# A change to a kernel

A Trainium2 kernel in raw Bass. Each change is traced through the code before it is run; then its result is given, and at the end why.

## The inputs

The reference program's inputs, by name, type and shape:

~~~text
r_price: float32 [2048]
r_x_cat: int32 [26, 2048]
L0_rec_emb_tables: float32 [26, 12500, 64]
L0_rec_Wp: float32 [1, 64]
L0_rec_bp: float32 [64]
L0_rec_W1: float32 [64, 128]
L0_rec_b1: float32 [128]
L0_rec_W2: float32 [128, 64]
L0_rec_b2: float32 [64]
L0_rec_Wt1: float32 [415, 256]
L0_rec_bt1: float32 [256]
L0_rec_Wt2: float32 [256, 1]
L0_rec_bt2: float32 [1]
~~~

## The kernel

This version passes the check below.

~~~python
from contextlib import ExitStack
import concourse.bass as bass
from concourse import mybir
FIELDS, VOCAB, BATCH, D = 26, 12500, 2048, 64
BM1, BM2, TM1 = 128, 64, 256
P = 128
TILES = BATCH // P
SLOTS = FIELDS + 1
PAD = 32
QUAD = 32
GROUP = P // QUAD
HALF = P // 2
GROUPS = HALF // GROUP
ROUNDS = 4
RG = GROUPS // ROUNDS
SLABS = -(-SLOTS // GROUP)
BANK = 512
CHUNKS = [(0, 8), (8, 16), (16, 24), (24, 26)]
WARM2, WARM3 = 1, 1
NPAIR = SLOTS * (SLOTS - 1) // 2
WP, BP, B1, B2, BT1, WT2, BT2 = 0, 1, 2, 3, 4, 6, 8
CONSTS = 9
def rec_kernel(nc, price, x_cat, table, consts, w1, w2, wt1_pairs, wt1_dense, out):
    fp32, i32, u32 = mybir.dt.float32, mybir.dt.int32, mybir.dt.uint32
    ALU, ACT = mybir.AluOpType, mybir.ActivationFunctionType
    with ExitStack() as ctx:
        def sb(name, shape, dt=fp32):
            return ctx.enter_context(nc.sbuf_tensor(name, shape, dt))
        def pb(name, shape):
            return ctx.enter_context(nc.psum_tensor(name, shape, fp32))
        def sem(name):
            return ctx.enter_context(nc.semaphore(name))
        raw_idx = sb("raw_idx", [P, TILES * FIELDS], i32)
        field_base = sb("field_base", [P, TILES * FIELDS], i32)
        wrap = sb("wrap", [P, TILES * FIELDS])
        wrapped = sb("wrapped", [P, TILES * FIELDS])
        clamped = sb("clamped", [P, TILES * FIELDS])
        row_idx = sb("row_idx", [P, (TILES + 1) * FIELDS])
        tile_idx = sb("tile_idx", [P, FIELDS], u32)
        gathered = sb("gathered", [P, FIELDS * D])
        feats = sb("feats", [P, HALF, PAD])
        gram = sb("gram", [P, SLABS * P])
        ident = sb("ident", [P, P])
        price_bc = sb("price_bc", [P, BATCH])
        dense = sb("dense", [D, P])
        hidden = sb("hidden", [BM1, P])
        dense_out = sb("dense_out", [BM2, P])
        top = sb("top", [P, 2 * P])
        scores = sb("scores", [1, BATCH])
        consts_sb = sb("consts_sb", [P, CONSTS])
        w1_sb, w2_sb = sb("w1_sb", [D, BM1]), sb("w2_sb", [BM1, BM2])
        wt1p_sb, wt1d_sb = sb("wt1p_sb", [P, SLABS * TM1]), sb("wt1d_sb", [BM2, TM1])
        def const(col, part=slice(0, P)):
            return consts_sb[part, col:col + 1]
        ps_gram = [pb(f"ps_gram{i}", [P, 2 * BANK]) for i in range(2)]
        ps_trans = [pb(f"ps_trans{i}", [P, BANK]) for i in range(2)]
        ps_mlp = pb("ps_mlp", [P, BANK])
        ps_score = pb("ps_score", [P, BANK])
        ps_top = [ps_mlp[:, 0:P], ps_mlp[:, P:2 * P]]
        ps_hidden = ps_mlp[:, 2 * P:3 * P]
        ps_dense_out = ps_mlp[0:BM2, 3 * P:4 * P]
        idx_loaded = sem("idx_loaded")
        base_made = sem("base_made")
        idx_step = sem("idx_step")
        small_loaded = sem("small_loaded")
        price_loaded = sem("price_loaded")
        pairs_loaded = sem("pairs_loaded")
        ident_zeroed = sem("ident_zeroed")
        ident_made = sem("ident_made")
        feats_zeroed = sem("feats_zeroed")
        tile_idx_set = [sem(f"tile_idx_set{c}") for c in range(len(CHUNKS))]
        chunk_gathered = [sem(f"chunk_gathered{c}") for c in range(len(CHUNKS))]
        chunk_transposed = [sem(f"chunk_transposed{c}") for c in range(len(CHUNKS))]
        trans_evac_dve = sem("trans_evac_dve")
        trans_evac_act = sem("trans_evac_act")
        dense_made = sem("dense_made")
        dense_slot_set = sem("dense_slot_set")
        hidden_summed = sem("hidden_summed")
        hidden_made = sem("hidden_made")
        dense_out_summed = sem("dense_out_summed")
        dense_out_made = sem("dense_out_made")
        gram_done = sem("gram_done")
        gram_evac_dve = sem("gram_evac_dve")
        gram_evac_act = sem("gram_evac_act")
        top_summed = sem("top_summed")
        top_made = sem("top_made")
        score_summed = sem("score_summed")
        score_stored = sem("score_stored")
        out_written = sem("out_written")
        rows = table.rearrange("f v d -> (f v) d")
        NC = len(CHUNKS)
        gram_to = gram[:, :].rearrange("p (j h g s) -> p h g j s", j=SLABS, h=2, g=GROUPS, s=GROUP)
        gram_from = [ps[:, :].rearrange("p (h g s j c) -> p h g s j c", h=2, g=RG, s=GROUP, j=PAD // GROUP, c=GROUP)
                     for ps in ps_gram]
        def evacuate_gram(copy, r, quads):
            last = None
            for s in quads:
                for c in range(GROUP):
                    last = copy(gram_to[QUAD * c:QUAD * (c + 1), :, RG * r:RG * (r + 1), :, s],
                                gram_from[r % 2][QUAD * s:QUAD * (s + 1), :, :, s, 0:SLABS, c])
            return last
        def evacuate_chunk(copy, c, q):
            f0, f1 = CHUNKS[c]
            n = (f1 - f0) // 2
            src = ps_trans[c % 2][:, 0:n * P].rearrange("p (k h b) -> p h b k", k=n, h=2)
            for h in range(2):
                last = copy(feats[D * h:D * (h + 1), :, 1 + f0 + q:f1 + q:2], src[D * q:D * (q + 1), h, :, :])
            return last
        block = ctx.enter_context(nc.Block())
        @block.sync
        def _(sp):
            sp.dma_start(raw_idx[:, :], x_cat).then_inc(idx_loaded, 16)
            sp.dma_start(price_bc[:, :], price.rearrange("(o b) -> o b", o=1).to_broadcast([P, BATCH])).then_inc(price_loaded, 16)
            sp.dma_start(wt1p_sb[:, :], wt1_pairs).then_inc(pairs_loaded, 16)
            sp.wait_ge(score_stored, TILES + 1)
            sp.dma_start(out.rearrange("(o b) -> o b", o=1), scores[:, :]).then_inc(out_written, 16)
            sp.wait_ge(out_written, 16)
        @block.gpsimd
        def _(pool):
            pool.iota(field_base[:, :], pattern=[[0, TILES], [VOCAB, FIELDS]], base=0, channel_multiplier=0)\
                .then_inc(base_made, 1)
            pool.memset(ident[:, :], 0.0).then_inc(ident_zeroed, 1)
            pool.wait_ge(ident_zeroed, 1)
            pool.affine_select(out=ident[:, :], in_=ident[:, :], compare_op=ALU.not_equal, fill=1.0,
                               base=0, pattern=[[-1, P]], channel_multiplier=1).then_inc(ident_made, 1)
            with pool.Fori(0, TILES) as t:
                for c, (f0, f1) in enumerate(CHUNKS):
                    pool.wait_ge(tile_idx_set[c], t + 1)
                    pool.nop(nofuse=True)
                    for f in range(f0, f1):
                        pool.indirect_dma_start(out=gathered[:, f * D:(f + 1) * D], out_offset=None, in_=rows,
                                                in_offset=bass.IndirectOffsetOnAxis(ap=tile_idx[:, f:f + 1], axis=0))\
                            .then_inc(chunk_gathered[c], 16)
        @block.scalar
        def _(act):
            act.dma_start(consts_sb[:, :], consts).then_inc(small_loaded, 16)
            act.dma_start(w1_sb[:, :], w1).then_inc(small_loaded, 16)
            act.dma_start(w2_sb[:, :], w2).then_inc(small_loaded, 16)
            act.dma_start(wt1d_sb[:, :], wt1_dense).then_inc(small_loaded, 16)
            act.wait_ge(small_loaded, 16 * 4)
            act.wait_ge(price_loaded, 16)
            act.wait_ge(feats_zeroed, 1)
            act.sem_inc(trans_evac_act, 2)
            act.sem_inc(gram_evac_act, 2)
            act.sem_inc(score_stored, 1)
            def dense_features(dst, part, first, n, t):
                return nc.scalar.activation(dst, price_bc[part, bass.ds(t * P + first, n)], ACT.Identity,
                                            bias=const(BP, part), scale=const(WP, part))
            def odd_fields(c, t, next_indices=True):
                f0, f1 = CHUNKS[c]
                act.wait_ge(chunk_transposed[c], t + 1)
                if next_indices:
                    nc.scalar.copy(tile_idx[:, f0:f1], row_idx[:, bass.ds((t + 1) * FIELDS + f0, f1 - f0)])\
                        .then_inc(tile_idx_set[c], 1)
                evacuate_chunk(nc.scalar.copy, c, 1).then_inc(trans_evac_act, 1)
            def store_scores(t):
                act.wait_ge(score_summed, t + 1)
                nc.scalar.activation(scores[:, bass.ds(t * P, P)], ps_score[0:1, 0:P], ACT.Identity,
                                     bias=const(BT2, slice(0, 1))).then_inc(score_stored, 1)
            def tile(t, first, last):
                dense_features(dense[:, :], slice(0, D), 0, P, t).then_inc(dense_made, 1)
                dense_features(feats[0:D, :, 0], slice(0, D), 0, HALF, t).then_inc(dense_slot_set, 1)
                dense_features(feats[D:P, :, 0], slice(D, P), HALF, HALF, t).then_inc(dense_slot_set, 1)
                odd_fields(1, t, not last)
                act.wait_ge(hidden_summed, t + 1)
                nc.scalar.activation(hidden[:, :], ps_hidden, ACT.Relu, bias=const(B1)).then_inc(hidden_made, 1)
                odd_fields(2, t, not last)
                act.wait_ge(dense_out_summed, t + 1)
                nc.scalar.activation(dense_out[:, :], ps_dense_out, ACT.Relu, bias=const(B2, slice(0, BM2)))\
                    .then_inc(dense_out_made, 1)
                odd_fields(3, t, not last)
                if not first:
                    store_scores(t - 1)
                for r in range(ROUNDS):
                    act.wait_ge(gram_done, ROUNDS * t + r + 1)
                    evacuate_gram(nc.scalar.copy, r, (2, 3)).then_inc(gram_evac_act, 1)
                if not last:
                    odd_fields(0, t + 1)
                act.wait_ge(top_summed, t + 1)
                nc.scalar.activation(top[:, 0:P], ps_top[0], ACT.Relu, bias=const(BT1)).then_inc(top_made, 1)
                nc.scalar.activation(top[:, P:2 * P], ps_top[1], ACT.Relu, bias=const(BT1 + 1)).then_inc(top_made, 1)
            odd_fields(0, 0)
            tile(0, True, False)
            with act.Fori(1, TILES - 1) as t:
                tile(t, False, False)
            tile(TILES - 1, False, True)
            store_scores(TILES - 1)
        @block.vector
        def _(dve):
            dve.wait_ge(idx_loaded, 16)
            nc.vector.tensor_scalar(wrap[:, :], raw_idx[:, :], 0.0, float(VOCAB), ALU.is_lt, ALU.mult)\
                .then_inc(idx_step, 1)
            dve.wait_ge(idx_step, 1)
            nc.vector.tensor_tensor(wrapped[:, :], wrap[:, :], raw_idx[:, :], ALU.add).then_inc(idx_step, 1)
            dve.wait_ge(idx_step, 2)
            nc.vector.tensor_scalar(clamped[:, :], wrapped[:, :], 0.0, float(VOCAB - 1), ALU.max, ALU.min)\
                .then_inc(idx_step, 1)
            dve.wait_ge(idx_step, 3)
            dve.wait_ge(base_made, 1)
            nc.vector.tensor_tensor(row_idx[:, 0:TILES * FIELDS], clamped[:, :], field_base[:, :], ALU.add)\
                .then_inc(idx_step, 1)
            dve.wait_ge(idx_step, 4)
            for c, (f0, f1) in enumerate(CHUNKS):
                nc.vector.tensor_copy(tile_idx[:, f0:f1], row_idx[:, f0:f1]).then_inc(tile_idx_set[c], 1)
            nc.vector.memset(row_idx[:, TILES * FIELDS:], 0.0).then_inc(idx_step, 1)
            nc.vector.memset(feats[:, :, :], 0.0).then_inc(feats_zeroed, 1)
            dve.wait_ge(feats_zeroed, 1)
            dve.sem_inc(trans_evac_dve, 2)
            dve.sem_inc(gram_evac_dve, 2)
            def even_fields(c, t):
                dve.wait_ge(chunk_transposed[c], t + 1)
                evacuate_chunk(nc.vector.tensor_copy, c, 0).then_inc(trans_evac_dve, 1)
            def tile(t, last):
                for c in range(1, NC):
                    even_fields(c, t)
                for r in range(ROUNDS):
                    dve.wait_ge(gram_done, ROUNDS * t + r + 1)
                    evacuate_gram(nc.vector.tensor_copy, r, (0, 1)).then_inc(gram_evac_dve, 1)
                if not last:
                    even_fields(0, t + 1)
            even_fields(0, 0)
            with dve.Fori(0, TILES - 1) as t:
                tile(t, False)
            tile(TILES - 1, True)
        @block.tensor
        def _(pe):
            pe.wait_ge(ident_made, 1)
            pe.wait_ge(small_loaded, 16 * 4)
            pe.wait_ge(pairs_loaded, 16)
            def transpose_chunk(t, c, warm=0):
                f0, f1 = CHUNKS[c]
                pe.wait_ge(trans_evac_dve, NC * t + c + 1)
                pe.wait_ge(trans_evac_act, NC * t + c + 1)
                for _ in range(warm):
                    nc.tensor.matmul(ps_trans[c % 2][:, :], ident[:, :], wt1p_sb[:, 0:BANK], start=True, stop=True)
                pe.wait_ge(chunk_gathered[c], 16 * (f1 - f0) * (t + 1))
                for k in range((f1 - f0) // 2):
                    f = f0 + 2 * k
                    last = nc.tensor.transpose(ps_trans[c % 2][:, k * P:(k + 1) * P],
                                               gathered[:, f * D:(f + 2) * D], ident[:, :])
                last.then_inc(chunk_transposed[c], 1)
            def score(t):
                pe.wait_ge(score_stored, t + 1)
                for m in range(2):
                    pe.wait_ge(top_made, 2 * t + 1 + m)
                    last = nc.tensor.matmul(ps_score[0:1, 0:P], const(WT2 + m), top[:, m * P:(m + 1) * P],
                                            start=(m == 0), stop=(m == 1))
                last.then_inc(score_summed, 1)
            def tile(t, first, last_tile):
                transpose_chunk(t, 1)
                if not first:
                    score(t - 1)
                pe.wait_ge(dense_made, t + 1)
                nc.tensor.matmul(ps_hidden, w1_sb[:, :], dense[:, :], start=True, stop=True).then_inc(hidden_summed, 1)
                transpose_chunk(t, 2, warm=WARM2 if last_tile else 0)
                pe.wait_ge(hidden_made, t + 1)
                nc.tensor.matmul(ps_dense_out, w2_sb[:, :], hidden[:, :], start=True, stop=True)\
                    .then_inc(dense_out_summed, 1)
                transpose_chunk(t, 3, warm=WARM3 if last_tile else 0)
                pe.wait_ge(trans_evac_dve, NC * t + NC + 2)
                pe.wait_ge(trans_evac_act, NC * t + NC + 2)
                pe.wait_ge(dense_slot_set, 2 * t + 2)
                for r in range(ROUNDS):
                    pe.wait_ge(gram_evac_dve, ROUNDS * t + r + 1)
                    pe.wait_ge(gram_evac_act, ROUNDS * t + r + 1)
                    for g in range(RG):
                        for h in range(2):
                            at = (RG * r + g) * GROUP
                            group = feats[D * h:D * (h + 1), at:at + GROUP, :].rearrange("p s j -> p (s j)")
                            last = nc.tensor.matmul(ps_gram[r % 2][:, h * BANK + g * P:h * BANK + (g + 1) * P],
                                                    group, group, start=True, stop=True)
                    last.then_inc(gram_done, 1)
                if not last_tile:
                    transpose_chunk(t + 1, 0)
                pe.wait_ge(dense_out_made, t + 1)
                pe.wait_ge(gram_evac_dve, ROUNDS * t + ROUNDS + 2)
                pe.wait_ge(gram_evac_act, ROUNDS * t + ROUNDS + 2)
                for m in range(2):
                    nc.tensor.matmul(ps_top[m], wt1d_sb[:, m * P:(m + 1) * P], dense_out[:, :], start=True, stop=False)
                    for j in range(SLABS):
                        last = nc.tensor.matmul(ps_top[m], wt1p_sb[:, j * TM1 + m * P:j * TM1 + (m + 1) * P],
                                                gram[:, j * P:(j + 1) * P], start=False, stop=(j == SLABS - 1))
                last.then_inc(top_summed, 1)
            transpose_chunk(0, 0)
            tile(0, True, False)
            with pe.Fori(1, TILES - 1) as t:
                tile(t, False, False)
            tile(TILES - 1, False, True)
            score(TILES - 1)
def pair_places():
    slot = [f + 1 for f in range(FIELDS)] + [0]
    places = []
    for a in range(SLOTS):
        for b in range(a + 1, SLOTS):
            i, j = sorted((slot[a], slot[b]))
            places.append((QUAD * (j % GROUP) + i, j // GROUP))
    return places
def kernel(**inputs):
    import numpy as _np
    import concourse.bacc as _bacc
    from concourse import mybir as _mybir
    from concourse.bass_utils import run_bass_kernel_spmd as _run
    x = {k: _np.asarray(v) for k, v in inputs.items()}
    wt1 = x["L0_rec_Wt1"]
    at = _np.array(pair_places())
    pairs = _np.zeros((P, SLABS, TM1), wt1.dtype)
    pairs[at[:, 0], at[:, 1]] = wt1[:NPAIR]
    consts = _np.zeros((P, CONSTS), wt1.dtype)
    for half in (0, D):
        consts[half:half + D, WP] = x["L0_rec_Wp"][0]
        consts[half:half + D, BP] = x["L0_rec_bp"]
    consts[:BM1, B1] = x["L0_rec_b1"]
    consts[:BM2, B2] = x["L0_rec_b2"]
    consts[:, BT1:BT1 + 2] = x["L0_rec_bt1"].reshape(2, P).T
    consts[:, WT2:WT2 + 2] = x["L0_rec_Wt2"].reshape(2, P).T
    consts[0, BT2] = x["L0_rec_bt2"][0]
    laid = {
        "price": x["r_price"],
        "x_cat": x["r_x_cat"].reshape(FIELDS, TILES, P).transpose(2, 1, 0).reshape(P, TILES * FIELDS),
        "table": x["L0_rec_emb_tables"],
        "consts": consts,
        "w1": x["L0_rec_W1"], "w2": x["L0_rec_W2"],
        "wt1_pairs": pairs.reshape(P, SLABS * TM1), "wt1_dense": wt1[NPAIR:],
    }
    nc = _bacc.Bacc("TRN2", target_bir_lowering=False, num_devices=1)
    arrays, args = {}, []
    for name, a in laid.items():
        a = _np.ascontiguousarray(a)
        arrays[f"in_{name}"] = a
        args.append(nc.dram_tensor(f"in_{name}", a.shape, _mybir.dt.from_np(a.dtype), kind="ExternalInput").ap())
    out = nc.dram_tensor("out_0", (BATCH,), _mybir.dt.float32, kind="ExternalOutput").ap()
    rec_kernel(nc, *args, out)
    r = _run(nc, [arrays], core_ids=[0])
    return r.results[0]["out_0"]
~~~

## The check

Each version is built for the chip and then run in the instruction-level simulator with its race detector on. The run must end, and the outputs must be finite and agree with the reference within bounds. A version can fail by a data race, a semaphore race, a deadlock, NaN or inf, wrong values, a read of memory that it has not written, or a refusal by the build. The simulator fills memory that was never written with NaN and refuses most reads of bytes that still belong to an earlier tile.

## Change 1, to the kernel above

~~~diff
--- before.py
+++ after.py
@@ -10,6 +10,8 @@
 QUAD = 32
 GROUP = P // QUAD
 HALF = P // 2
+UNITS = 2
+UNIT = HALF // UNITS
 GROUPS = HALF // GROUP
 ROUNDS = 4
 RG = GROUPS // ROUNDS
@@ -31,7 +33,8 @@
         def sem(name):
             return ctx.enter_context(nc.semaphore(name))
         raw_idx = sb("raw_idx", [P, TILES * FIELDS], i32)
-        field_base = sb("field_base", [P, TILES * FIELDS], i32)
+        field_base = sb("field_base", [P, FIELDS], i32)
+        last_base = sb("last_base", [P, FIELDS], i32)
         wrap = sb("wrap", [P, TILES * FIELDS])
         wrapped = sb("wrapped", [P, TILES * FIELDS])
         clamped = sb("clamped", [P, TILES * FIELDS])
@@ -54,14 +57,16 @@
             return consts_sb[part, col:col + 1]
         ps_gram = [pb(f"ps_gram{i}", [P, 2 * BANK]) for i in range(2)]
         ps_trans = [pb(f"ps_trans{i}", [P, BANK]) for i in range(2)]
-        ps_mlp = pb("ps_mlp", [P, BANK])
-        ps_score = pb("ps_score", [P, BANK])
-        ps_top = [ps_mlp[:, 0:P], ps_mlp[:, P:2 * P]]
-        ps_hidden = ps_mlp[:, 2 * P:3 * P]
-        ps_dense_out = ps_mlp[0:BM2, 3 * P:4 * P]
+        ps_mlp = [pb(f"ps_mlp{i}", [P, BANK]) for i in range(2)]
+        ps_top = [ps_mlp[m][:, 0:P] for m in range(2)]
+        ps_hidden = ps_mlp[0][:, P:2 * P]
+        ps_dense_out = ps_mlp[0][0:BM2, 2 * P:3 * P]
+        ps_score = ps_mlp[1][0:1, P:2 * P]
+        first_idx_loaded = sem("first_idx_loaded")
         idx_loaded = sem("idx_loaded")
         base_made = sem("base_made")
         idx_step = sem("idx_step")
+        rows_made = sem("rows_made")
         small_loaded = sem("small_loaded")
         price_loaded = sem("price_loaded")
         pairs_loaded = sem("pairs_loaded")
@@ -82,7 +87,7 @@
         gram_done = sem("gram_done")
         gram_evac_dve = sem("gram_evac_dve")
         gram_evac_act = sem("gram_evac_act")
-        top_summed = sem("top_summed")
+        top_summed = [sem(f"top_summed{m}") for m in range(2)]
         top_made = sem("top_made")
         score_summed = sem("score_summed")
         score_stored = sem("score_stored")
@@ -106,10 +111,24 @@
             for h in range(2):
                 last = copy(feats[D * h:D * (h + 1), :, 1 + f0 + q:f1 + q:2], src[D * q:D * (q + 1), h, :, :])
             return last
+        def evacuate_unit_chunk(copy, c, kk):
+            f0, f1 = CHUNKS[c]
+            src = ps_trans[c % 2][:, :].rearrange("p (m q h b) -> p m q h b", m=BANK // P, q=2, h=2)
+            for u in range(UNITS):
+                slots = [s for s in range(f0 + kk, f1, 2) if s // (FIELDS // 2) == u]
+                if not slots:
+                    continue
+                m0, n, f = (slots[0] - f0) // 2, len(slots), 1 + 2 * (slots[0] % (FIELDS // 2))
+                for h in range(2):
+                    for q in range(2):
+                        dst = feats[D * h:D * (h + 1), UNIT * u:UNIT * (u + 1), f + q:f + q + 4 * n - 3:4]
+                        last = copy(dst.rearrange("p b m -> p m b"), src[D * kk:D * (kk + 1), m0:m0 + n, q, h, :])
+            return last
         block = ctx.enter_context(nc.Block())
         @block.sync
         def _(sp):
-            sp.dma_start(raw_idx[:, :], x_cat).then_inc(idx_loaded, 16)
+            sp.dma_start(raw_idx[:, 0:FIELDS], x_cat[:, 0:FIELDS]).then_inc(first_idx_loaded, 16)
+            sp.dma_start(raw_idx[:, FIELDS:], x_cat[:, FIELDS:]).then_inc(idx_loaded, 16)
             sp.dma_start(price_bc[:, :], price.rearrange("(o b) -> o b", o=1).to_broadcast([P, BATCH])).then_inc(price_loaded, 16)
             sp.dma_start(wt1p_sb[:, :], wt1_pairs).then_inc(pairs_loaded, 16)
             sp.wait_ge(score_stored, TILES + 1)
@@ -117,8 +136,12 @@
             sp.wait_ge(out_written, 16)
         @block.gpsimd
         def _(pool):
-            pool.iota(field_base[:, :], pattern=[[0, TILES], [VOCAB, FIELDS]], base=0, channel_multiplier=0)\
-                .then_inc(base_made, 1)
+            pool.iota(field_base[:, :], pattern=[[VOCAB, FIELDS]], base=0, channel_multiplier=0).then_inc(base_made, 1)
+            for q in range(2):
+                pool.wait_ge(base_made, q + 1)
+                pool.iota(last_base[HALF * q:HALF * (q + 1), :], pattern=[[0, UNITS], [2 * VOCAB, FIELDS // 2]],
+                          base=q * VOCAB, channel_multiplier=0).then_inc(base_made, 1)
+            pool.wait_ge(base_made, 3)
             pool.memset(ident[:, :], 0.0).then_inc(ident_zeroed, 1)
             pool.wait_ge(ident_zeroed, 1)
             pool.affine_select(out=ident[:, :], in_=ident[:, :], compare_op=ALU.not_equal, fill=1.0,
@@ -140,88 +163,135 @@
             act.wait_ge(small_loaded, 16 * 4)
             act.wait_ge(price_loaded, 16)
             act.wait_ge(feats_zeroed, 1)
+            act.wait_ge(rows_made, 3)
             act.sem_inc(trans_evac_act, 2)
             act.sem_inc(gram_evac_act, 2)
             act.sem_inc(score_stored, 1)
             def dense_features(dst, part, first, n, t):
                 return nc.scalar.activation(dst, price_bc[part, bass.ds(t * P + first, n)], ACT.Identity,
                                             bias=const(BP, part), scale=const(WP, part))
-            def odd_fields(c, t, next_indices=True):
+            def odd_fields(c, t, next_indices=True, evacuate=evacuate_chunk):
                 f0, f1 = CHUNKS[c]
                 act.wait_ge(chunk_transposed[c], t + 1)
                 if next_indices:
                     nc.scalar.copy(tile_idx[:, f0:f1], row_idx[:, bass.ds((t + 1) * FIELDS + f0, f1 - f0)])\
                         .then_inc(tile_idx_set[c], 1)
-                evacuate_chunk(nc.scalar.copy, c, 1).then_inc(trans_evac_act, 1)
-            def store_scores(t):
-                act.wait_ge(score_summed, t + 1)
-                nc.scalar.activation(scores[:, bass.ds(t * P, P)], ps_score[0:1, 0:P], ACT.Identity,
-                                     bias=const(BT2, slice(0, 1))).then_inc(score_stored, 1)
-            def tile(t, first, last):
+                evacuate(nc.scalar.copy, c, 1).then_inc(trans_evac_act, 1)
+            def gram_round(r, t):
+                act.wait_ge(gram_done, ROUNDS * t + r + 1)
+                evacuate_gram(nc.scalar.copy, r, (2, 3)).then_inc(gram_evac_act, 1)
+            def dense_parts(t):
                 dense_features(dense[:, :], slice(0, D), 0, P, t).then_inc(dense_made, 1)
                 dense_features(feats[0:D, :, 0], slice(0, D), 0, HALF, t).then_inc(dense_slot_set, 1)
                 dense_features(feats[D:P, :, 0], slice(D, P), HALF, HALF, t).then_inc(dense_slot_set, 1)
-                odd_fields(1, t, not last)
+            def hidden_relu(t):
                 act.wait_ge(hidden_summed, t + 1)
                 nc.scalar.activation(hidden[:, :], ps_hidden, ACT.Relu, bias=const(B1)).then_inc(hidden_made, 1)
-                odd_fields(2, t, not last)
+            def dense_out_relu(t):
                 act.wait_ge(dense_out_summed, t + 1)
                 nc.scalar.activation(dense_out[:, :], ps_dense_out, ACT.Relu, bias=const(B2, slice(0, BM2)))\
                     .then_inc(dense_out_made, 1)
-                odd_fields(3, t, not last)
+            def top_relu(t):
+                act.wait_ge(top_summed[0], t + 1)
+                nc.scalar.activation(top[:, 0:P], ps_top[0], ACT.Relu, bias=const(BT1)).then_inc(top_made, 1)
+            def store_scores(t):
+                act.wait_ge(score_summed, t + 1)
+                nc.scalar.activation(scores[:, bass.ds(t * P, P)], ps_score, ACT.Identity,
+                                     bias=const(BT2, slice(0, 1))).then_inc(score_stored, 1)
+            def tile(t, first=False, next_evacuate=evacuate_chunk):
+                dense_parts(t)
+                odd_fields(1, t)
+                hidden_relu(t)
+                odd_fields(2, t)
+                dense_out_relu(t)
+                odd_fields(3, t)
                 if not first:
                     store_scores(t - 1)
                 for r in range(ROUNDS):
-                    act.wait_ge(gram_done, ROUNDS * t + r + 1)
-                    evacuate_gram(nc.scalar.copy, r, (2, 3)).then_inc(gram_evac_act, 1)
-                if not last:
-                    odd_fields(0, t + 1)
-                act.wait_ge(top_summed, t + 1)
-                nc.scalar.activation(top[:, 0:P], ps_top[0], ACT.Relu, bias=const(BT1)).then_inc(top_made, 1)
-                nc.scalar.activation(top[:, P:2 * P], ps_top[1], ACT.Relu, bias=const(BT1 + 1)).then_inc(top_made, 1)
+                    gram_round(r, t)
+                odd_fields(0, t + 1, evacuate=next_evacuate)
+                top_relu(t)
             odd_fields(0, 0)
-            tile(0, True, False)
-            with act.Fori(1, TILES - 1) as t:
-                tile(t, False, False)
-            tile(TILES - 1, False, True)
-            store_scores(TILES - 1)
+            tile(0, first=True)
+            with act.Fori(1, TILES - 2) as t:
+                tile(t)
+            tile(TILES - 2, next_evacuate=evacuate_unit_chunk)
+            t = TILES - 1
+            dense_parts(t)
+            odd_fields(1, t, False, evacuate_unit_chunk)
+            hidden_relu(t)
+            dense_out_relu(t)
+            store_scores(t - 1)
+            for r in range(ROUNDS // 2):
+                gram_round(r, t)
+            odd_fields(2, t, False, evacuate_unit_chunk)
+            odd_fields(3, t, False, evacuate_unit_chunk)
+            for r in range(ROUNDS // 2, ROUNDS):
+                gram_round(r, t)
+            top_relu(t)
+            store_scores(t)
         @block.vector
         def _(dve):
+            steps = [0]
+            def step(instruction):
+                instruction.then_inc(idx_step, 1)
+                steps[0] += 1
+                dve.wait_ge(idx_step, steps[0])
+            def clamp(a, b):
+                step(nc.vector.tensor_scalar(wrap[:, a:b], raw_idx[:, a:b], 0.0, float(VOCAB), ALU.is_lt, ALU.mult))
+                step(nc.vector.tensor_tensor(wrapped[:, a:b], wrap[:, a:b], raw_idx[:, a:b], ALU.add))
+                step(nc.vector.tensor_scalar(clamped[:, a:b], wrapped[:, a:b], 0.0, float(VOCAB - 1), ALU.max, ALU.min))
+            dve.wait_ge(first_idx_loaded, 16)
+            clamp(0, FIELDS)
+            dve.wait_ge(base_made, 3)
+            for c, (f0, f1) in enumerate(CHUNKS):
+                nc.vector.tensor_tensor(tile_idx[:, f0:f1], clamped[:, f0:f1], field_base[:, f0:f1], ALU.add)\
+                    .then_inc(tile_idx_set[c], 1)
             dve.wait_ge(idx_loaded, 16)
-            nc.vector.tensor_scalar(wrap[:, :], raw_idx[:, :], 0.0, float(VOCAB), ALU.is_lt, ALU.mult)\
-                .then_inc(idx_step, 1)
-            dve.wait_ge(idx_step, 1)
-            nc.vector.tensor_tensor(wrapped[:, :], wrap[:, :], raw_idx[:, :], ALU.add).then_inc(idx_step, 1)
-            dve.wait_ge(idx_step, 2)
-            nc.vector.tensor_scalar(clamped[:, :], wrapped[:, :], 0.0, float(VOCAB - 1), ALU.max, ALU.min)\
-                .then_inc(idx_step, 1)
-            dve.wait_ge(idx_step, 3)
-            dve.wait_ge(base_made, 1)
-            nc.vector.tensor_tensor(row_idx[:, 0:TILES * FIELDS], clamped[:, :], field_base[:, :], ALU.add)\
-                .then_inc(idx_step, 1)
-            dve.wait_ge(idx_step, 4)
-            for c, (f0, f1) in enumerate(CHUNKS):
-                nc.vector.tensor_copy(tile_idx[:, f0:f1], row_idx[:, f0:f1]).then_inc(tile_idx_set[c], 1)
-            nc.vector.memset(row_idx[:, TILES * FIELDS:], 0.0).then_inc(idx_step, 1)
+            clamp(FIELDS, TILES * FIELDS)
+            a, b = FIELDS, (TILES - 1) * FIELDS
+            nc.vector.tensor_tensor(row_idx[:, a:b].rearrange("p (t f) -> p t f", f=FIELDS),
+                                    clamped[:, a:b].rearrange("p (t f) -> p t f", f=FIELDS),
+                                    field_base[:, :].rearrange("p (o f) -> p o f", o=1)
+                                    .to_broadcast([P, TILES - 2, FIELDS]), ALU.add).then_inc(rows_made, 1)
+            nc.vector.tensor_tensor(row_idx[:, b:b + FIELDS], clamped[:, b:b + FIELDS], last_base[:, :], ALU.add)\
+                .then_inc(rows_made, 1)
+            nc.vector.memset(row_idx[:, TILES * FIELDS:], 0.0).then_inc(rows_made, 1)
             nc.vector.memset(feats[:, :, :], 0.0).then_inc(feats_zeroed, 1)
             dve.wait_ge(feats_zeroed, 1)
+            dve.wait_ge(small_loaded, 16 * 4)
             dve.sem_inc(trans_evac_dve, 2)
             dve.sem_inc(gram_evac_dve, 2)
-            def even_fields(c, t):
+            def even_fields(c, t, evacuate=evacuate_chunk):
                 dve.wait_ge(chunk_transposed[c], t + 1)
-                evacuate_chunk(nc.vector.tensor_copy, c, 0).then_inc(trans_evac_dve, 1)
-            def tile(t, last):
+                evacuate(nc.vector.tensor_copy, c, 0).then_inc(trans_evac_dve, 1)
+            def gram_round(r, t):
+                dve.wait_ge(gram_done, ROUNDS * t + r + 1)
+                evacuate_gram(nc.vector.tensor_copy, r, (0, 1)).then_inc(gram_evac_dve, 1)
+            def top_relu(t):
+                dve.wait_ge(top_summed[1], t + 1)
+                nc.vector.tensor_scalar(top[:, P:2 * P], ps_top[1], const(BT1 + 1), 0.0, ALU.add, ALU.max)\
+                    .then_inc(top_made, 1)
+            def tile(t, next_evacuate=evacuate_chunk):
                 for c in range(1, NC):
                     even_fields(c, t)
                 for r in range(ROUNDS):
-                    dve.wait_ge(gram_done, ROUNDS * t + r + 1)
-                    evacuate_gram(nc.vector.tensor_copy, r, (0, 1)).then_inc(gram_evac_dve, 1)
-                if not last:
-                    even_fields(0, t + 1)
+                    gram_round(r, t)
+                even_fields(0, t + 1, next_evacuate)
+                top_relu(t)
             even_fields(0, 0)
-            with dve.Fori(0, TILES - 1) as t:
-                tile(t, False)
-            tile(TILES - 1, True)
+            with dve.Fori(0, TILES - 2) as t:
+                tile(t)
+            tile(TILES - 2, evacuate_unit_chunk)
+            t = TILES - 1
+            even_fields(1, t, evacuate_unit_chunk)
+            for r in range(ROUNDS // 2):
+                gram_round(r, t)
+            even_fields(2, t, evacuate_unit_chunk)
+            even_fields(3, t, evacuate_unit_chunk)
+            for r in range(ROUNDS // 2, ROUNDS):
+                gram_round(r, t)
+            top_relu(t)
         @block.tensor
         def _(pe):
             pe.wait_ge(ident_made, 1)
@@ -239,28 +309,18 @@
                     last = nc.tensor.transpose(ps_trans[c % 2][:, k * P:(k + 1) * P],
                                                gathered[:, f * D:(f + 2) * D], ident[:, :])
                 last.then_inc(chunk_transposed[c], 1)
-            def score(t):
-                pe.wait_ge(score_stored, t + 1)
-                for m in range(2):
-                    pe.wait_ge(top_made, 2 * t + 1 + m)
-                    last = nc.tensor.matmul(ps_score[0:1, 0:P], const(WT2 + m), top[:, m * P:(m + 1) * P],
-                                            start=(m == 0), stop=(m == 1))
-                last.then_inc(score_summed, 1)
-            def tile(t, first, last_tile):
-                transpose_chunk(t, 1)
-                if not first:
-                    score(t - 1)
+            def hidden_layer(t):
                 pe.wait_ge(dense_made, t + 1)
                 nc.tensor.matmul(ps_hidden, w1_sb[:, :], dense[:, :], start=True, stop=True).then_inc(hidden_summed, 1)
-                transpose_chunk(t, 2, warm=WARM2 if last_tile else 0)
+            def dense_out_layer(t):
                 pe.wait_ge(hidden_made, t + 1)
                 nc.tensor.matmul(ps_dense_out, w2_sb[:, :], hidden[:, :], start=True, stop=True)\
                     .then_inc(dense_out_summed, 1)
-                transpose_chunk(t, 3, warm=WARM3 if last_tile else 0)
-                pe.wait_ge(trans_evac_dve, NC * t + NC + 2)
-                pe.wait_ge(trans_evac_act, NC * t + NC + 2)
+            def gram_rounds(t, rounds, chunks):
+                pe.wait_ge(trans_evac_dve, NC * t + chunks + 2)
+                pe.wait_ge(trans_evac_act, NC * t + chunks + 2)
                 pe.wait_ge(dense_slot_set, 2 * t + 2)
-                for r in range(ROUNDS):
+                for r in rounds:
                     pe.wait_ge(gram_evac_dve, ROUNDS * t + r + 1)
                     pe.wait_ge(gram_evac_act, ROUNDS * t + r + 1)
                     for g in range(RG):
@@ -270,23 +330,52 @@
                             last = nc.tensor.matmul(ps_gram[r % 2][:, h * BANK + g * P:h * BANK + (g + 1) * P],
                                                     group, group, start=True, stop=True)
                     last.then_inc(gram_done, 1)
-                if not last_tile:
-                    transpose_chunk(t + 1, 0)
-                pe.wait_ge(dense_out_made, t + 1)
-                pe.wait_ge(gram_evac_dve, ROUNDS * t + ROUNDS + 2)
-                pe.wait_ge(gram_evac_act, ROUNDS * t + ROUNDS + 2)
+            def top_layer(t):
                 for m in range(2):
+                    if m == 0:
+                        pe.wait_ge(dense_out_made, t + 1)
+                    else:
+                        pe.wait_ge(score_stored, t + 1)
                     nc.tensor.matmul(ps_top[m], wt1d_sb[:, m * P:(m + 1) * P], dense_out[:, :], start=True, stop=False)
+                    if m == 0:
+                        pe.wait_ge(gram_evac_dve, ROUNDS * t + ROUNDS + 2)
+                        pe.wait_ge(gram_evac_act, ROUNDS * t + ROUNDS + 2)
                     for j in range(SLABS):
                         last = nc.tensor.matmul(ps_top[m], wt1p_sb[:, j * TM1 + m * P:j * TM1 + (m + 1) * P],
                                                 gram[:, j * P:(j + 1) * P], start=False, stop=(j == SLABS - 1))
-                last.then_inc(top_summed, 1)
+                    last.then_inc(top_summed[m], 1)
+            def score(t):
+                pe.wait_ge(top_made, 2 * t + 2)
+                for m in range(2):
+                    last = nc.tensor.matmul(ps_score, const(WT2 + m), top[:, m * P:(m + 1) * P],
+                                            start=(m == 0), stop=(m == 1))
+                last.then_inc(score_summed, 1)
+            def tile(t, first=False):
+                transpose_chunk(t, 1)
+                if not first:
+                    score(t - 1)
+                hidden_layer(t)
+                transpose_chunk(t, 2)
+                dense_out_layer(t)
+                transpose_chunk(t, 3)
+                gram_rounds(t, range(ROUNDS), NC)
+                transpose_chunk(t + 1, 0)
+                top_layer(t)
             transpose_chunk(0, 0)
-            tile(0, True, False)
+            tile(0, first=True)
             with pe.Fori(1, TILES - 1) as t:
-                tile(t, False, False)
-            tile(TILES - 1, False, True)
-            score(TILES - 1)
+                tile(t)
+            t = TILES - 1
+            transpose_chunk(t, 1)
+            score(t - 1)
+            hidden_layer(t)
+            dense_out_layer(t)
+            gram_rounds(t, range(ROUNDS // 2), 2)
+            transpose_chunk(t, 2, warm=WARM2)
+            transpose_chunk(t, 3, warm=WARM3)
+            gram_rounds(t, range(ROUNDS // 2, ROUNDS), NC)
+            top_layer(t)
+            score(t)
 def pair_places():
     slot = [f + 1 for f in range(FIELDS)] + [0]
     places = []
@@ -314,9 +403,13 @@
     consts[:, BT1:BT1 + 2] = x["L0_rec_bt1"].reshape(2, P).T
     consts[:, WT2:WT2 + 2] = x["L0_rec_Wt2"].reshape(2, P).T
     consts[0, BT2] = x["L0_rec_bt2"][0]
+    cat = x["r_x_cat"].reshape(FIELDS, TILES, P)
+    idx = cat.transpose(2, 1, 0).copy()
+    idx[:, -1] = cat[:, -1].reshape(FIELDS // 2, 2, 2, UNITS, UNIT).transpose(1, 2, 4, 3, 0).reshape(P, FIELDS)
+    idx = idx.reshape(P, TILES * FIELDS)
     laid = {
         "price": x["r_price"],
-        "x_cat": x["r_x_cat"].reshape(FIELDS, TILES, P).transpose(2, 1, 0).reshape(P, TILES * FIELDS),
+        "x_cat": idx,
         "table": x["L0_rec_emb_tables"],
         "consts": consts,
         "w1": x["L0_rec_W1"], "w2": x["L0_rec_W2"],
~~~

### Trace

1. Hunks in order.
 - Constants: `UNITS = 2`, `UNIT = 32`.
 - SBUF: `field_base` shrinks to [128, 26]; `last_base` is new.
 - PSUM: `ps_mlp` becomes two banks; hidden and dense_out share bank 0 with top 0, score shares bank 1 with top 1.
 - Semaphores: `first_idx_loaded`, `rows_made`, a pair `top_summed`.
 - `evacuate_unit_chunk` is new; the index DMA is split; Pool gets three iotas.
 - ACT: a `rows_made` wait, only the first top relu, last tile unrolled.
 - DVE: index work split, second top relu, last tile unrolled.
 - PE: `top_layer` split, `score` waits changed, last tile runs two gram rounds before chunks 2 and 3.
 - Host: the last tile's indices are permuted.

2. Space. PSUM: gram 2 x 2 banks, trans 2, mlp 2, which is the 8 banks available. SBUF: `field_base` loses 1560 bytes per partition and `last_base` adds 104, so the sum falls.

3. Does each index buffer have a writer before its reader? The first DMA fills `raw_idx[:, 0:26]`; `clamp(0, FIELDS)` follows `first_idx_loaded` 16, and `step` waits after each operation. `tile_idx` takes clamped + `field_base` after `base_made` 3. The remaining columns follow `idx_loaded`. `row_idx` columns 26..389 are 14 tiles, matching `[P, TILES - 2, FIELDS]`; columns 390..415 use `last_base`; 416 on are zeroed. Columns 0..25 are never written, but `odd_fields(c, t)` reads tile t+1, from 1 up to 15, and t = 15 passes False. ACT waits `rows_made` 3, made by three DVE increments only. Every read is covered.

4. Are the new index operands legal? The iotas write partitions 0–63 and 64–127, steps 0 and 25000, bases 0 and 12500, 26 elements each. Pool waits 1, 2, 3 on its own increments. The broadcast add has a step of 0 on a free dimension; both SBUF inputs start at partition 0. The largest row, 324999, is below 2^24, where the Trainium skill's Vector page calls integer conversion exact.

5. Does the permutation match the base? The reshape axes are (fp, q, h, u, b); `transpose(1, 2, 4, 3, 0)` gives partition q*64 + h*32 + b and column u*13 + fp. The needed base is (2*fp + q)*12500; `last_base` on half q, column u*13 + fp, gives 25000*fp + 12500*q. Equal.

6. Does the evacuation undo it? The transpose of columns s = f0 + 2k, s + 1 places (kk, d) on partitions and (q, h, b) on columns of block k. The view `(m q h b)` has 4*2*2*32 = 512 columns. For chunk 1, kk = 0: slots 8, 10, 12 are u = 0, m0 = 0, f = 17; slot 14 is u = 1, fp = 1, m0 = 3, f = 3. For kk = 1: 9, 11 with u = 0, f = 19; 13, 15 with u = 1, m0 = 2, f = 1. Destination 1 + 2*fp + q with step 4 is right because fp rises by 2. Four items from f + q end before f + q + 13. Chunk 3 reads block 0 only, which was written. Source and destination are both (p, n, 32), batch h*64 + u*32 + b. Units 0 and 1 cover s 0..12 and 13..25, so no stale slot remains.

7. Do rounds 0 and 1 of tile 15 see complete data? RG = 4, so they read positions 0..31, which is unit 0; s 0..12 lies in chunks 0 and 1. `gram_rounds(t, range(2), 2)` waits 64 on each evacuation semaphore: 2 initial plus 62 evacuations, 60 from earlier tiles and two here. `dense_slot_set` 32 covers slot 0. Rounds 2 and 3 wait 66, all 64. Chunks 2 and 3 are transposed behind the first rounds, so their `feats` writes follow those reads; TensorE matmuls complete in program order by the skill's TensorE page.

8. Does chunk 0 of tile 15 overwrite `feats` under tile 14's gram? Its transpose is issued after round 3 of tile 14, and both evacuators wait on `chunk_transposed[0]` 16. Closed by that wait.

9. `ps_trans` reuse in tile 15: chunk 2 waits 63, meaning 61 evacuations, including chunk 0; its warm matmul follows that wait. Chunk 3 waits 64, including chunk 1. The DVE and ACT queues evacuate chunks 2 and 3 only after gram rounds 0 and 1, as PE issues them.

10. Bank 0 sharing: PE writes hidden, and touches the bank again only after `hidden_made`; dense_out only until `dense_out_made`. Top 0 starts after that. ACT reads top 0 after `top_summed[0]`, while PE writes bank 1. Next hidden follows `score(t)`, which waits `top_made` 2t + 2. The `start=True` clears happen when no other group in the bank is open.

11. Bank 1: could top 1 be written while a score in the same bank is being read? `pe.wait_ge(score_stored, t + 1)` sits before m = 1; with initial 1, it requires score t-1 stored. For t = 0 the value 1 suffices. Score t writes only after both relus, so the DVE read is over; ACT stores after `score_summed`. DVE and ACT reads of this bank are separated by PE's score, or by PE's top 1 behind the `score_stored` wait.

12. Can `top_made` 2t + 2 be met by the wrong increments? ACT and DVE each add one per tile, and the next tile's relus need `top_summed` issued after `score(t)`. So both must have arrived. The same chain keeps `top`, `hidden`, `dense_out` and `gram` from being overwritten early.

13. Does the startup or tail cycle? DVE waits `small_loaded`, whose DMAs ACT issues before its own waits on DVE. Tile 14: PE does chunk 0 of 15, then top; ACT and DVE evacuate chunk 0, then relu. Tile 15 on ACT: dense, chunk 1, hidden, dense_out, score 14, rounds 0–1, chunks 2–3, rounds 2–3, relu, store; PE's order supplies each. Round 2 waits gram evacuation 63: 61 done, through round 0. Top waits 66, all 64. `score_stored` reaches 17 for the output DMA.

14. DVE's new relu reads one PSUM tensor with an SBUF `[P, 1]` scalar, loaded under `small_loaded` 64, and writes fp32 SBUF. The removed `score_stored` wait in `score` is carried by `top_layer`, earlier on PE.

15. Forecast: no fault was found. The riskiest new access is rounds 0–1 reading half of `feats` before chunks 2 and 3; the wait for 64 together with slot split s // 13 closes it. A pass is expected.

Verdict before the run: it passes the check (chance of passing: 88 in 100).

### Result

The version passed the check.

## Why change 1 passed

A near version failed with a data race:

~~~text
RaceCondition: Serialization hazard (Pool instruction with Q7 core 4 writing SBUF partitions 64-79 then Pool instruction with Q7 core 0 writing SBUF partitions 64-79): the earlier instruction is Pool instruction #6 and engine Pool is only synchronized with Pool instructions through #4 when the current instruction issues; two Q7 cores both reading, or both writing, the same 16 SBUF partitions at the same time can corrupt data and hang the Pool engine (seen on trn2 hardware). Make the Pool engine wait for the earlier instruction's completion before it issues the current one.
Earlier instruction:
[cut]
~~~

From that version to this one:

~~~diff
--- before.py
+++ after.py
@@ -139,6 +139,8 @@
             pool.iota(field_base[:, :], pattern=[[VOCAB, FIELDS]], base=0, channel_multiplier=0).then_inc(base_made, 1)
             for q in range(2):
+                pool.wait_ge(base_made, q + 1)
                 pool.iota(last_base[HALF * q:HALF * (q + 1), :], pattern=[[0, UNITS], [2 * VOCAB, FIELDS // 2]],
                           base=q * VOCAB, channel_multiplier=0).then_inc(base_made, 1)
+            pool.wait_ge(base_made, 3)
             pool.memset(ident[:, :], 0.0).then_inc(ident_zeroed, 1)
             pool.wait_ge(ident_zeroed, 1)
~~~

The easiest place to break is Pool's setup. The field_base iota starts at partition 0, so core 4 writes partitions 64-79. With `q = 1`, the `last_base` iota starts at partition 64, so core 0 writes 64-79. The tensors differ, but the rule, which comes from the message, concerns partitions: two Q7 cores both writing the same 16 at once can corrupt data and hang the engine. Its words "core 4 writing SBUF partitions 64-79 then ... core 0" likely name exactly these two iotas, since the lower `last_base` iota covers only 0-63.

Program order is no protection. The Trainium skill's GPSIMD page says consecutive Pool instructions are not a barrier between cores. The near version lacked `pool.wait_ge(base_made, q + 1)`; here values 1 and 2 hold each `last_base` iota until the previous iota has completed. `pool.wait_ge(base_made, 3)` does the same before the memset of `ident`, which starts at 0 and so would put core 4 on 64-79 just after core 0. No run of a version missing only one of these waits is shown. In the kernel before the change, one iota and the `ident` operations all started at partition 0, so each core kept its own partitions.

On a chip. No chip run of this version is shown, and a pass in the simulator leaves that open.

The trace in hindsight. The pass was reached without its main risk. Step 4 wrote "Pool waits 1, 2, 3 on its own increments" but not that these waits keep cores 4 and 0 apart on partitions 64-79; step 15 put the risk in rounds 0-1. Steps 5 to 7 and 11 support the layout and reuse correctly.

Step 3 is false in "reads tile t+1, from 1 up to 15, and t = 15 passes False". In `tile(TILES - 2, ...)`, `odd_fields(0, t + 1, evacuate=next_evacuate)` leaves `next_indices` True at t = 15, so it reads tile 16, columns 416 to 423. The `row_idx` memset and `rows_made` 3 cover that read. The passing run settles, for the simulator, the index permutation and the last tile's early gram rounds.

To carry over. When a change adds a Pool compute instruction whose operand starts at a nonzero partition, map its Q7 cores from that start and check for a completion wait against neighbouring Pool instructions on the same 16 partitions, even when the tensors differ.
